# A change to a kernel

A Trainium2 kernel in Tile. Each change is traced through the code before it is run; then its result is given, and at the end why.

## The inputs

From the reference program:

~~~python
kernel_name = 'mk_adaln_ffn_d1_seqx_r4_8bed85'
~~~

The reference program's inputs, by name, type and shape:

~~~text
x: float32 [64, 64, 1024]
cond_128: float32 [64, 128]
fside_S_0: float32 [64]
L0_cond_weight: float32 [64, 16, 9]
L0_cond_c_weight: float32 [64, 128]
L0_ffn_gate: float32 [8, 16]
L0_ffn_kernel: float32 [1024, 1024]
L0_ffn_bias: float32 [1024]
L0_ffn_lora_A: float32 [16, 32, 1024]
L0_ffn_lora_B: float32 [16, 1024, 32]
L0_ffn_lora_A_shared: float32 [32, 1024]
L0_ffn_lora_B_shared: float32 [1024, 32]
~~~

## The kernel

This version passes the check below.

~~~python
from contextlib import ExitStack
import concourse.bass as bass
import concourse.tile as tile
from concourse import mybir
from concourse.masks import make_identity
from concourse._compat import with_exitstack
F32 = mybir.dt.float32
F32R = mybir.dt.float32r
ALU = mybir.AluOpType
ACTF = mybir.ActivationFunctionType
PSUM = bass.MemoryType.PSUM
P = 128
NS, C, L = 64, 64, 1024
G, CG, OG, KW = 4, 16, 16, 9
D = 1024
NB, NL, R = 8, 16, 32
NT = NS // 2
BT = NT // NB
JB = 129
CH = ((0, 352), (352, 320), (672, 352))
CA = 1
DS = 3 * R
NBIAS = 2
E = mybir.EngineType
ORDERED = (E.PE, E.SP)
AW = 8 * R
@with_exitstack
def adaln_ffn(ctx: ExitStack, tc: tile.TileContext, xt, x, tw, w0, w1, w2, la, lb, gt,
              las, lbs, cw, ct, fs, bias, out):
    nc = tc.nc
    wsrc = (w0, w1, w2)
    const = ctx.enter_context(tc.tile_pool(name="const", bufs=1))
    pcv = ctx.enter_context(tc.tile_pool(name="pcv", bufs=2, space=PSUM))
    pmm = ctx.enter_context(tc.tile_pool(name="pmm", bufs=6, space=PSUM))
    raw = ctx.enter_context(tc.tile_pool(name="raw", bufs=7))
    dram = ctx.enter_context(tc.tile_pool(name="dram", bufs=2, space=bass.MemoryType.DRAM))
    work = ctx.enter_context(tc.tile_pool(name="work", bufs=2))
    def f32(t):
        return t.bitcast(F32)
    def hi_of(dst, src):
        nc.scalar.copy(dst, src)
    def lo_of(dst, src, hi, eng=None):
        (eng or nc.vector).tensor_tensor(dst, src, f32(hi), ALU.subtract)
    xin, xsp = {}, {}
    def load(i, g=0, n=G):
        if i not in xin:
            xin[i] = work.tile([P, G, 2, JB], F32, tag="xt", name=f"xt{i}", bufs=2)
        nc.sync.dma_start(xin[i][:, g:g + n], xt[i][:, g:g + n])
    def split(i, g=0, n=G, eng=None):
        if i not in xsp:
            xsp[i] = [work.tile([P, G, 2, JB], F32R, tag=t, name=f"{t}{i}", bufs=2) for t in ("xh", "xl")]
        t, (h, l) = xin[i], xsp[i]
        s = slice(g, g + n)
        hi_of(h[:, s], t[:, s])
        lo_of(l[:, s], t[:, s], h[:, s], eng)
    th = const.tile([P, 2, G, P], F32R, name="th")
    tl = const.tile([P, 2, G, P], F32R, name="tl")
    cadd = const.tile([P, G, NS], F32, name="cadd")
    cps, zs, ysp = {}, {}, {}
    def conv(i, hf):
        h, l = xsp[i]
        ps = pcv.tile([P, 2, 2, P], F32, tag="cv", name=f"cv{i}_{hf}")
        cps[i, hf] = ps
        for gg in range(2):
            g = 2 * hf + gg
            prods = [(kt, a, b) for a, b in ((th, h), (tl, h), (th, l)) for kt in range(2)]
            for n, (kt, a, b) in enumerate(prods):
                nc.tensor.matmul(ps[:, gg], a[:, kt, g, :], b[:, g, :, kt:kt + P],
                                 start=(n == 0), stop=(n == len(prods) - 1))
    def turned(i, hf, act=False):
        if hf == 0:
            zs[i] = (work.tile([P, G, 2, P], F32, tag="v", name=f"v{i}", bufs=1),
                     work.tile([P, 8, P], F32, tag="z", name=f"z{i}", bufs=1))
        v, z = zs[i]
        g0 = 2 * hf
        ps = cps.pop((i, hf))
        if act:
            for gg in range(2):
                for n in range(2):
                    m = 2 * i + n
                    nc.scalar.activation(v[:, g0 + gg, n], ps[:, gg, n], ACTF.Identity,
                                         bias=cadd[:, g0 + gg, m:m + 1])
        else:
            c = cadd[:, g0:g0 + 2, 2 * i:2 * i + 2]
            nc.vector.tensor_tensor(v[:, g0:g0 + 2], ps, c.unsqueeze(3).to_broadcast([P, 2, 2, P]), ALU.add)
        nc.vector.transpose(
            z[:, :, hf * 64:hf * 64 + 64].rearrange("p k (m o) -> p m k o", o=OG),
            v[:, g0:g0 + 2].rearrange("p g n j -> p (g n j)"))
    def halves(i, m=0, n=P):
        if i not in ysp:
            ysp[i] = [work.tile([P, 8, P], F32R, tag=t, name=f"{t}{i}", bufs=2) for t in ("yh", "yl")]
        yh, yl = ysp[i]
        z = zs[i][1][:, :, m:m + n]
        hi_of(yh[:, :, m:m + n], z)
        lo_of(yl[:, :, m:m + n], z, yh[:, :, m:m + n])
    sar = work.tile([DS, 8, P], F32, tag="xr", name="sar", bufs=2)
    sbr = work.tile([DS, D], F32, tag="xr", name="sbr", bufs=2)
    sa = work.tile([DS, 8, P], F32R, tag="ot", name="sa", bufs=2)
    sb = work.tile([DS, D], F32R, tag="ot", name="sb", bufs=2)
    def shared(dst, src, q, eng=None):
        hi_of(dst, src)
        rows = slice(q * R, q * R + R)
        lo_of(dst[rows], src[rows], dst[rows], eng)
    wh = [const.tile([P, 8, 352], F32R, name=f"wh{c}") for c in range(3)]
    wl = [const.tile([P, 8, 352], F32R, name=f"wl{c}") for c in range(3)]
    wst = {}
    def wload(c, k0, to=None):
        wr = raw.tile([P, 2, CH[c][1]], F32, tag="st", name=f"wr{c}_{k0}") if to is None else to
        nc.sync.dma_start(wr, wsrc[c][:, k0:k0 + 2, :])
        wst[c, k0] = wr
    pf = {}
    def fmm(c, k0, pool=(pcv, "cv")):
        c0, n = CH[c]
        for k in (k0, k0 + 1):
            pf[c, k] = pool[0].tile([P, n], F32, tag=pool[1], name=f"pf{c}_{k}")
            nc.tensor.matmul(pf[c, k], sa[:, k, :], sb[:, c0:c0 + n], start=True, stop=True)
    def fold(c, k0, eng=None, fill=()):
        n = CH[c][1]
        wr = wst.pop((c, k0))
        for k in (k0, k0 + 1):
            nc.vector.tensor_tensor(wr[:, k - k0, :], wr[:, k - k0, :], pf.pop((c, k)), ALU.add)
            for w, m in fill[k - k0:k - k0 + 1]:
                mix(0, w, (m,))
        h, l = wh[c][:, k0:k0 + 2, :n], wl[c][:, k0:k0 + 2, :n]
        hi_of(h, wr)
        lo_of(l, wr, h, eng)
    lora = [const.tile([P, NL, AW], F32, name="lora_a")]
    gat = const.tile([P, NL, NB], F32, name="gat")
    def lload(w, n0, n):
        nc.sync.dma_start(lora[w][:, n0:n0 + n, :], (la, lb)[w][:, n0:n0 + n, :])
    bst = [const.tile([DS + NBIAS, D], F32R, name=f"bst{n}") for n in range(2)]
    eff = {}
    def mix(b, w, ns):
        if b not in eff:
            eff[b] = work.tile([P, 2, AW], F32, tag="eff", name=f"eff{b}", bufs=2)
        e = eff[b][:, w]
        for n in ns:
            if n == 0:
                nc.vector.tensor_scalar(e, lora[w][:, 0], gat[:, 0, b:b + 1], None, ALU.mult)
            else:
                nc.vector.scalar_tensor_tensor(e, lora[w][:, n], gat[:, n, b:b + 1], e, ALU.mult, ALU.add)
    def put_a(b):
        e = eff[b][:, 0].rearrange("p (k r) -> p k r", r=R)
        h = wh[CA][:, :, 320:352]
        hi_of(h, e)
        lo_of(wl[CA][:, :, 320:352], e, h)
    def put_b(b, q=nc.gpsimd):
        t = work.tile([P, 2, AW], F32R, tag="bhl", name=f"bhl{b}", bufs=1)
        hi_of(t[:, 0], eff[b][:, 1])
        lo_of(t[:, 1], eff[b][:, 1], t[:, 0])
        sc = dram.tile([P, 2, AW], F32, tag="bsc", name=f"bsc{b}")
        q.dma_start(sc, f32(t))
        for n, part in enumerate((0, 1, 0)):
            q.dma_start(
                f32(bst[b % 2][n * R:n * R + R, :]).rearrange("r (c d) -> r c d", d=AW),
                sc[:, part].rearrange("(c r) d -> r c d", r=R))
    axt = [const.tile([DS + NBIAS, P], F32R, name=f"axt{n}") for n in range(2)]
    ident = const.tile([P, P], F32, name="ident")
    acc, axs, xrs, ots = {}, {}, {}, {}
    def residual(i):
        xrs[i] = work.tile([P, D], F32, tag="xr", name=f"xr{i}", bufs=2)
        nc.sync.dma_start(xrs[i], x[i * P:(i + 1) * P, :])
    def product(i, c, ks=range(8)):
        yh, yl = ysp[i]
        n = CH[c][1]
        m = n + R if c == CA else n
        if ks[0] == 0:
            acc[i, c] = pmm.tile([P, 352], F32, tag="mm", name=f"mm{i}_{c}")
        ps = acc[i, c]
        for k in ks:
            for q, (a, b) in enumerate(((yh, wh), (yh, wl), (yl, wh))):
                nc.tensor.matmul(ps[:, :m], a[:, k, :], b[c][:, k, :m],
                                 start=(k == 0 and q == 0), stop=(k == 7 and q == 2))
    def lora_out(i):
        axs[i] = work.tile([P, 3, R], F32, tag="axs", name=f"axs{i}")
        nc.scalar.copy(axs[i], acc[i, CA][:, 320:352].unsqueeze(1).to_broadcast([P, 3, R]))
    def turn(i):
        pt = pcv.tile([DS, P], F32, tag="cv", name=f"pt{i}")
        nc.tensor.transpose(pt, axs.pop(i).rearrange("p a r -> p (a r)"), ident)
        at = axt[i % 2]
        hi_of(at[0:DS, :], pt)
        lo_of(at[2 * R:3 * R, :], pt[2 * R:3 * R, :], at[2 * R:3 * R, :])
    def finish(i, c):
        c0, n = CH[c]
        if i not in ots:
            ots[i] = work.tile([P, D], F32, tag="ot", name=f"ot{i}", bufs=2)
        ot, ps = ots[i], acc.pop((i, c))
        nc.tensor.matmul(ps[:, :n], axt[i % 2], bst[(i // BT) % 2][:, c0:c0 + n],
                         start=False, stop=True, skip_group_check=True)
        nc.vector.tensor_tensor(ot[:, c0:c0 + n], ps[:, :n], xrs[i][:, c0:c0 + n], ALU.add)
    def store(i, c0=0, n=D):
        nc.scalar.dma_start(out[i * P:(i + 1) * P, c0:c0 + n], ots[i][:, c0:c0 + n])
    twr = work.tile([P, 2, G, P], F32, tag="v", name="twr", bufs=1)
    cwt = work.tile([P, G, P], F32, tag="eff", name="cwt", bufs=2)
    ctt = const.tile([P, NS], F32, name="ctt")
    fst = const.tile([P, G], F32, name="fst")
    bia = const.tile([P, 8], F32, name="bia")
    bih = const.tile([P, NBIAS, 8], F32R, name="bih")
    nc.gpsimd.dma_start(ctt, ct)
    nc.gpsimd.dma_start(cwt, cw)
    nc.gpsimd.dma_start(fst, fs)
    nc.gpsimd.dma_start(gat, gt)
    nc.gpsimd.dma_start(bia, bias)
    for t in axt:
        nc.gpsimd.memset(f32(t[DS:DS + NBIAS, :]), 1.0)
    make_identity(nc, ident)
    n0 = CH[0][1]
    for g in (0, 2):
        nc.sync.dma_start(twr[:, :, g:g + 2], tw[:, :, g:g + 2])
        load(0, g, 2)
    nc.sync.dma_start(sar, las)
    nc.sync.dma_start(sbr[:, :n0], lbs[:, :n0])
    wload(0, 0)
    load(1)
    wload(0, 2)
    wload(0, 4)
    wload(0, 6)
    nc.sync.dma_start(sbr[:, n0:], lbs[:, n0:])
    for k0 in range(0, 8, 2):
        wload(2, k0)
    lload(0, 0, 8)
    lload(0, 8, 8)
    for k0 in range(0, 4, 2):
        wload(1, k0)
    load(2)
    lora.append(const.tile([P, NL, AW], F32, name="lora_b"))
    lload(1, 0, 8)
    for k0 in range(4, 8, 2):
        wload(1, k0)
    lload(1, 8, 8)
    load(3)
    pool, early = nc.gpsimd, (pmm, "mm")
    for g in (0, 2):
        s = (slice(None), slice(None), slice(g, g + 2))
        hi_of(th[s], twr[s])
        lo_of(tl[s], twr[s], th[s])
        split(0, g, 2)
    shared(sa, sar, 2)
    shared(sb[:, :n0], sbr[:, :n0], 1, pool)
    hi_of(bih[:, 0, :], bia)
    lo_of(bih[:, 1, :], bia, bih[:, 0, :])
    for t in bst:
        for n in range(NBIAS):
            nc.gpsimd.dma_start(f32(t[DS + n:DS + n + 1, :]).rearrange("o (p d) -> o p d", p=P), f32(bih[:, n, :]))
    conv(0, 0)
    pc = pmm.tile([P, G, NS], F32, tag="mm", name="pc")
    for g in range(G):
        nc.tensor.matmul(pc[:, g, :], cwt[:, g, :], ctt, start=True, stop=True)
    nc.vector.tensor_tensor(cadd, pc, fst.unsqueeze(2).to_broadcast([P, G, NS]), ALU.add)
    conv(0, 1)
    fmm(0, 0, early)
    fmm(0, 2, early)
    split(1, eng=pool)
    turned(0, 0, True)
    fold(0, 0, pool)
    turned(0, 1, True)
    conv(1, 0)
    fmm(0, 4, early)
    halves(0, 0, 64)
    halves(0, 64, 64)
    fold(0, 2)
    fold(0, 4, pool)
    conv(1, 1)
    fmm(0, 6, early)
    turned(1, 0, True)
    fold(0, 6)
    shared(sb[:, n0:], sbr[:, n0:], 1)
    turned(1, 1, True)
    product(0, 0, range(0, 2))
    fmm(2, 0, early)
    product(0, 0, range(2, 5))
    fmm(2, 2, early)
    product(0, 0, range(5, 8))
    halves(1)
    fold(2, 0, pool)
    fmm(2, 4)
    fold(2, 2, pool)
    product(1, 0, range(0, 3))
    fold(2, 4, pool, ((0, 0), (0, 1)))
    fmm(2, 6)
    product(1, 0, range(3, 6))
    fold(2, 6, None, ((0, 2), (0, 3)))
    fmm(1, 0)
    product(1, 0, range(6, 8))
    fold(1, 0, pool, ((0, 4), (0, 5)))
    product(0, 2, range(0, 3))
    fmm(1, 2)
    fold(1, 2, pool, ((0, 6), (0, 7)))
    product(0, 2, range(3, 6))
    mix(0, 0, range(8, 9))
    fmm(1, 4)
    product(0, 2, range(6, 8))
    split(2)
    fold(1, 4, pool, ((0, 9), (0, 10)))
    mix(0, 0, range(11, 12))
    product(1, 2, range(0, 2))
    fmm(1, 6)
    fold(1, 6, None, ((0, 12), (0, 13)))
    mix(0, 0, range(14, 16))
    put_a(0)
    product(1, 2, range(2, 8))
    conv(2, 0)
    conv(2, 1)
    mix(0, 1, range(0, 16))
    put_b(0, nc.sync)
    product(0, 1)
    turned(2, 0, True)
    turned(2, 1, True)
    lora_out(0)
    halves(2)
    split(3)
    residual(0)
    residual(1)
    product(1, 1)
    lora_out(1)
    turn(0)
    turn(1)
    for i in range(2, NT):
        b, q = divmod(i, BT)
        fill = []
        if b + 1 < NB and q < BT - 1:
            for n in range(NL * q // (BT - 1) if b else 0, NL * (q + 1) // (BT - 1)):
                fill += [(0, n), (1, n)]
        def filler(n):
            for w, m in fill[:n]:
                mix(b + 1, w, (m,))
            del fill[:n]
        if i + 2 < NT:
            load(i + 2)
        residual(i)
        if i + 1 < NT:
            conv(i + 1, 0)
            conv(i + 1, 1)
        if i == 2:
            for j in range(2):
                for c in (0, 2, 1):
                    finish(j, c)
            store(0)
        store(i - 1)
        if i + 1 < NT:
            turned(i + 1, 0)
            turned(i + 1, 1)
            filler(3)
            halves(i + 1)
        if i + 2 < NT:
            split(i + 2, eng=pool)
        filler(2)
        product(i, 1)
        lora_out(i)
        product(i, 0, range(0, 4))
        turn(i)
        product(i, 0, range(4, 8))
        finish(i, 1)
        finish(i, 0)
        if b + 1 < NB and q == BT - 1:
            put_a(b + 1)
        filler(len(fill))
        if b + 1 < NB and q == BT - 2:
            put_b(b + 1)
        product(i, 2)
        finish(i, 2)
    store(NT - 1)
    last = {}
    nosync = mybir.DependencyInfo(mybir.DependencyClass.NoSync, mybir.DependencyReason.DATA)
    for ins in list(nc.cur_bb.bb.instructions):
        if ins.engine in ORDERED:
            if ins.engine in last:
                tc.add_manual_dep(ins, last[ins.engine].name, nosync, reason="issue order")
            last[ins.engine] = ins
def kernel(x, cond_128, fside_S_0, L0_cond_weight, L0_cond_c_weight, L0_ffn_gate, L0_ffn_kernel,
           L0_ffn_bias, L0_ffn_lora_A, L0_ffn_lora_B, L0_ffn_lora_A_shared, L0_ffn_lora_B_shared):
    import numpy as np
    import concourse.bacc as bacc
    from concourse.bass_utils import run_bass_kernel_spmd
    f = np.float32
    x, cond, fside, w, c_w, gate, kern, bias, lo_a, lo_b, sh_a, sh_b = (
        np.asarray(a) for a in (
            x, cond_128, fside_S_0, L0_cond_weight, L0_cond_c_weight, L0_ffn_gate, L0_ffn_kernel,
            L0_ffn_bias, L0_ffn_lora_A, L0_ffn_lora_B, L0_ffn_lora_A_shared, L0_ffn_lora_B_shared))
    xp = np.zeros((NS, C, 8 * JB), f)
    xp[:, :, 4:4 + L] = x
    xt = xp.reshape(NT, 2, G, CG, JB, 8).transpose(0, 5, 3, 2, 1, 4).reshape(NT, P, G, 2, JB)
    tw = np.zeros((8, CG, 2, G, 8, OG), f)
    wg = w.reshape(G, OG, CG, KW)
    for kt in range(2):
        for ti in range(8):
            for to in range(8):
                k = 8 * kt + ti - to
                if 0 <= k < KW:
                    tw[ti, :, kt, :, to, :] = wg[:, :, :, k].transpose(2, 0, 1)
    tw = tw.reshape(P, 2, G, P)
    wk = kern.reshape(4, 32, 4, 2, D).transpose(2, 1, 0, 3, 4).reshape(P, 8, D)
    ws = [wk[:, :, c0:c0 + n] for c0, n in CH]
    la = lo_a.reshape(NL, R, 4, 32, 4, 2).transpose(4, 3, 0, 2, 5, 1).reshape(P, NL, AW)
    lb = lo_b.reshape(NL, 4, AW, R).transpose(1, 3, 0, 2).reshape(P, NL, AW)
    gt = np.broadcast_to(gate.T.reshape(1, NL, NB), (P, NL, NB))
    las = sh_a.reshape(R, 4, 32, 4, 2).transpose(0, 1, 4, 3, 2).reshape(R, D)
    las = np.concatenate([las] * 3)
    lbs = np.concatenate([sh_b.T] * 3)
    cw = np.broadcast_to(c_w.T.reshape(P, G, 1, OG), (P, G, 8, OG)).reshape(P, G, P)
    fs = np.broadcast_to(fside.reshape(G, 1, OG), (G, 8, OG)).reshape(G, P).T
    xr = x.reshape(NT, 2, G, OG, L).transpose(0, 2, 1, 3, 4).reshape(NS * C, L)
    given = [xt, xr, tw, *ws, la, lb, gt, las, lbs, cw, cond.T, fs, bias.reshape(P, 8)]
    nc = bacc.Bacc("TRN2", target_bir_lowering=False, num_devices=1)
    arrays, args = {}, []
    for n, a in enumerate(given):
        a = np.ascontiguousarray(a)
        arrays[f"in_{n}_dram"] = a
        args.append(nc.dram_tensor(f"in_{n}_dram", a.shape, mybir.dt.from_np(a.dtype), kind="ExternalInput").ap())
    args.append(nc.dram_tensor("out_0_dram", (NS * C, D), F32, kind="ExternalOutput").ap())
    with tile.TileContext(nc) as tc:
        adaln_ffn(tc, *args)
    r = run_bass_kernel_spmd(nc, [arrays], core_ids=[0])
    return np.ascontiguousarray(
        r.results[0]["out_0_dram"].reshape(NT, G, 2, OG, L).transpose(0, 2, 1, 3, 4)).reshape(NS, C, L)
~~~

## The check

Each version is built for the chip and then run in the instruction-level simulator with its race detector on. The run must end, and the outputs must be finite and agree with the reference within bounds. A version can fail by a data race, a semaphore race, a deadlock, NaN or inf, wrong values, a read of memory that it has not written, or a refusal by the build. The simulator fills memory that was never written with NaN and refuses most reads of bytes that still belong to an earlier tile. Tile gives a tile its slot at its first write; tiles of one tag take their slots in the order in which the code first writes them, while other ready work may be reordered; a deadlock over slots is found when the kernel is built.

## Change 1, to the kernel above

~~~diff
--- before.py
+++ after.py
@@ -22,7 +22,7 @@
 DS = 3 * R
 NBIAS = 2
 E = mybir.EngineType
-ORDERED = (E.PE, E.SP)
+ORDERED = (E.PE, E.DVE, E.SP)
 AW = 8 * R
 @with_exitstack
 def adaln_ffn(ctx: ExitStack, tc: tile.TileContext, xt, x, tw, w0, w1, w2, la, lb, gt,
@@ -67,7 +67,7 @@
             for n, (kt, a, b) in enumerate(prods):
                 nc.tensor.matmul(ps[:, gg], a[:, kt, g, :], b[:, g, :, kt:kt + P],
                                  start=(n == 0), stop=(n == len(prods) - 1))
-    def turned(i, hf, act=False):
+    def evac(i, hf, act=False):
         if hf == 0:
             zs[i] = (work.tile([P, G, 2, P], F32, tag="v", name=f"v{i}", bufs=1),
                      work.tile([P, 8, P], F32, tag="z", name=f"z{i}", bufs=1))
@@ -83,16 +83,23 @@
         else:
             c = cadd[:, g0:g0 + 2, 2 * i:2 * i + 2]
             nc.vector.tensor_tensor(v[:, g0:g0 + 2], ps, c.unsqueeze(3).to_broadcast([P, 2, 2, P]), ALU.add)
+    def turned(i, hf, act=None):
+        if act is not None:
+            evac(i, hf, act)
+        v, z = zs[i]
+        g0 = 2 * hf
         nc.vector.transpose(
             z[:, :, hf * 64:hf * 64 + 64].rearrange("p k (m o) -> p m k o", o=OG),
             v[:, g0:g0 + 2].rearrange("p g n j -> p (g n j)"))
-    def halves(i, m=0, n=P):
+    def halves(i, m=0, n=P, hi=True, lo=True):
         if i not in ysp:
             ysp[i] = [work.tile([P, 8, P], F32R, tag=t, name=f"{t}{i}", bufs=2) for t in ("yh", "yl")]
         yh, yl = ysp[i]
         z = zs[i][1][:, :, m:m + n]
-        hi_of(yh[:, :, m:m + n], z)
-        lo_of(yl[:, :, m:m + n], z, yh[:, :, m:m + n])
+        if hi:
+            hi_of(yh[:, :, m:m + n], z)
+        if lo:
+            lo_of(yl[:, :, m:m + n], z, yh[:, :, m:m + n])
     sar = work.tile([DS, 8, P], F32, tag="xr", name="sar", bufs=2)
     sbr = work.tile([DS, D], F32, tag="xr", name="sbr", bufs=2)
     sa = work.tile([DS, 8, P], F32R, tag="ot", name="sa", bufs=2)
@@ -114,16 +121,16 @@
         for k in (k0, k0 + 1):
             pf[c, k] = pool[0].tile([P, n], F32, tag=pool[1], name=f"pf{c}_{k}")
             nc.tensor.matmul(pf[c, k], sa[:, k, :], sb[:, c0:c0 + n], start=True, stop=True)
-    def fold(c, k0, eng=None, fill=()):
-        n = CH[c][1]
-        wr = wst.pop((c, k0))
+    def fadd(c, k0, fill=()):
+        wr = wst[c, k0]
         for k in (k0, k0 + 1):
             nc.vector.tensor_tensor(wr[:, k - k0, :], wr[:, k - k0, :], pf.pop((c, k)), ALU.add)
             for w, m in fill[k - k0:k - k0 + 1]:
                 mix(0, w, (m,))
-        h, l = wh[c][:, k0:k0 + 2, :n], wl[c][:, k0:k0 + 2, :n]
-        hi_of(h, wr)
-        lo_of(l, wr, h, eng)
+        hi_of(wh[c][:, k0:k0 + 2, :CH[c][1]], wr)
+    def flo(c, k0, eng=None):
+        n = CH[c][1]
+        lo_of(wl[c][:, k0:k0 + 2, :n], wst.pop((c, k0)), wh[c][:, k0:k0 + 2, :n], eng)
     lora = [const.tile([P, NL, AW], F32, name="lora_a")]
     gat = const.tile([P, NL, NB], F32, name="gat")
     def lload(w, n0, n):
@@ -191,28 +198,29 @@
     def store(i, c0=0, n=D):
         nc.scalar.dma_start(out[i * P:(i + 1) * P, c0:c0 + n], ots[i][:, c0:c0 + n])
     twr = work.tile([P, 2, G, P], F32, tag="v", name="twr", bufs=1)
-    cwt = work.tile([P, G, P], F32, tag="eff", name="cwt", bufs=2)
+    cwt = const.tile([P, G, OG], F32, name="cwt")
     ctt = const.tile([P, NS], F32, name="ctt")
     fst = const.tile([P, G], F32, name="fst")
     bia = const.tile([P, 8], F32, name="bia")
     bih = const.tile([P, NBIAS, 8], F32R, name="bih")
-    nc.gpsimd.dma_start(ctt, ct)
-    nc.gpsimd.dma_start(cwt, cw)
+    nc.scalar.dma_start(cwt, cw)
+    nc.scalar.dma_start(ctt, ct)
     nc.gpsimd.dma_start(fst, fs)
+    nc.gpsimd.dma_start(bia, bias)
     nc.gpsimd.dma_start(gat, gt)
-    nc.gpsimd.dma_start(bia, bias)
     for t in axt:
         nc.gpsimd.memset(f32(t[DS:DS + NBIAS, :]), 1.0)
     make_identity(nc, ident)
     n0 = CH[0][1]
-    for g in (0, 2):
-        nc.sync.dma_start(twr[:, :, g:g + 2], tw[:, :, g:g + 2])
-        load(0, g, 2)
+    nc.sync.dma_start(twr[:, :, 0:2], tw[:, :, 0:2])
+    load(0, 0, 2)
     nc.sync.dma_start(sar, las)
     nc.sync.dma_start(sbr[:, :n0], lbs[:, :n0])
+    nc.sync.dma_start(twr[:, :, 2:4], tw[:, :, 2:4])
+    load(0, 2, 2)
     wload(0, 0)
+    wload(0, 2)
     load(1)
-    wload(0, 2)
     wload(0, 4)
     wload(0, 6)
     nc.sync.dma_start(sbr[:, n0:], lbs[:, n0:])
@@ -230,82 +238,110 @@
     lload(1, 8, 8)
     load(3)
     pool, early = nc.gpsimd, (pmm, "mm")
-    for g in (0, 2):
+    def wsplit(g):
         s = (slice(None), slice(None), slice(g, g + 2))
         hi_of(th[s], twr[s])
         lo_of(tl[s], twr[s], th[s])
         split(0, g, 2)
+    cwe = work.tile([P, G, P], F32, tag="eff", name="cwe", bufs=2)
+    nc.vector.tensor_copy(cwe.rearrange("p g (t o) -> p g t o", o=OG),
+                          cwt.unsqueeze(2).to_broadcast([P, G, 8, OG]))
+    pc = pmm.tile([P, G, NS], F32, tag="mm", name="pc")
+    for g in range(G):
+        nc.tensor.matmul(pc[:, g, :], cwe[:, g], ctt, start=True, stop=True)
+    wsplit(0)
+    nc.vector.tensor_tensor(cadd, pc, fst.unsqueeze(2).to_broadcast([P, G, NS]), ALU.add)
+    conv(0, 0)
     shared(sa, sar, 2)
     shared(sb[:, :n0], sbr[:, :n0], 1, pool)
+    wsplit(2)
+    fmm(0, 0, early)
+    fmm(0, 2, early)
+    conv(0, 1)
+    evac(0, 0, True)
+    fadd(0, 0)
+    turned(0, 0)
+    flo(0, 0, pool)
+    halves(0, 0, 64, lo=False)
+    evac(0, 1)
+    split(1, eng=pool)
+    halves(0, 0, 64, hi=False)
+    turned(0, 1)
+    halves(0, 64, 64, lo=False)
+    fmm(0, 4, early)
+    fadd(0, 2)
+    halves(0, 64, 64, hi=False)
+    conv(1, 0)
+    fadd(0, 4)
+    flo(0, 2, pool)
+    fmm(0, 6, early)
+    conv(1, 1)
+    evac(1, 0, True)
+    fadd(0, 6)
+    product(0, 0, range(0, 2))
+    flo(0, 4)
+    evac(1, 1, True)
+    shared(sb[:, n0:], sbr[:, n0:], 1, pool)
+    turned(1, 0)
+    flo(0, 6, pool)
+    turned(1, 1)
+    product(0, 0, range(2, 4))
+    fmm(2, 0, early)
+    halves(1)
+    product(0, 0, range(4, 6))
+    fmm(2, 2, early)
+    fadd(2, 0)
+    flo(2, 0, pool)
+    fadd(2, 2)
+    flo(2, 2, pool)
+    product(0, 0, range(6, 8))
+    fmm(2, 4)
+    fadd(2, 4)
+    product(1, 0, range(0, 3))
+    fmm(2, 6)
+    fadd(2, 6)
+    flo(2, 4, pool)
+    product(1, 0, range(3, 6))
+    fmm(1, 0)
+    flo(2, 6)
+    fadd(1, 0, ((0, 0), (0, 1)))
+    flo(1, 0, pool)
+    mix(0, 0, (2, 3))
+    product(1, 0, range(6, 8))
+    fmm(1, 2)
+    fadd(1, 2, ((0, 4), (0, 5)))
+    flo(1, 2, pool)
+    mix(0, 0, (6, 7))
+    product(0, 2)
+    split(2, eng=pool)
+    fmm(1, 4)
+    fadd(1, 4, ((0, 8), (0, 9)))
+    flo(1, 4, pool)
+    mix(0, 0, (10, 11))
+    product(1, 2, range(0, 4))
+    fmm(1, 6)
+    fadd(1, 6, ((0, 12), (0, 13)))
+    mix(0, 0, (14,))
+    flo(1, 6)
+    mix(0, 0, (15,))
+    put_a(0)
+    product(1, 2, range(4, 8))
+    conv(2, 0)
+    conv(2, 1)
     hi_of(bih[:, 0, :], bia)
     lo_of(bih[:, 1, :], bia, bih[:, 0, :])
+    evac(2, 0, True)
+    evac(2, 1, True)
     for t in bst:
         for n in range(NBIAS):
-            nc.gpsimd.dma_start(f32(t[DS + n:DS + n + 1, :]).rearrange("o (p d) -> o p d", p=P), f32(bih[:, n, :]))
-    conv(0, 0)
-    pc = pmm.tile([P, G, NS], F32, tag="mm", name="pc")
-    for g in range(G):
-        nc.tensor.matmul(pc[:, g, :], cwt[:, g, :], ctt, start=True, stop=True)
-    nc.vector.tensor_tensor(cadd, pc, fst.unsqueeze(2).to_broadcast([P, G, NS]), ALU.add)
-    conv(0, 1)
-    fmm(0, 0, early)
-    fmm(0, 2, early)
-    split(1, eng=pool)
-    turned(0, 0, True)
-    fold(0, 0, pool)
-    turned(0, 1, True)
-    conv(1, 0)
-    fmm(0, 4, early)
-    halves(0, 0, 64)
-    halves(0, 64, 64)
-    fold(0, 2)
-    fold(0, 4, pool)
-    conv(1, 1)
-    fmm(0, 6, early)
-    turned(1, 0, True)
-    fold(0, 6)
-    shared(sb[:, n0:], sbr[:, n0:], 1)
-    turned(1, 1, True)
-    product(0, 0, range(0, 2))
-    fmm(2, 0, early)
-    product(0, 0, range(2, 5))
-    fmm(2, 2, early)
-    product(0, 0, range(5, 8))
-    halves(1)
-    fold(2, 0, pool)
-    fmm(2, 4)
-    fold(2, 2, pool)
-    product(1, 0, range(0, 3))
-    fold(2, 4, pool, ((0, 0), (0, 1)))
-    fmm(2, 6)
-    product(1, 0, range(3, 6))
-    fold(2, 6, None, ((0, 2), (0, 3)))
-    fmm(1, 0)
-    product(1, 0, range(6, 8))
-    fold(1, 0, pool, ((0, 4), (0, 5)))
-    product(0, 2, range(0, 3))
-    fmm(1, 2)
-    fold(1, 2, pool, ((0, 6), (0, 7)))
-    product(0, 2, range(3, 6))
-    mix(0, 0, range(8, 9))
-    fmm(1, 4)
-    product(0, 2, range(6, 8))
-    split(2)
-    fold(1, 4, pool, ((0, 9), (0, 10)))
-    mix(0, 0, range(11, 12))
-    product(1, 2, range(0, 2))
-    fmm(1, 6)
-    fold(1, 6, None, ((0, 12), (0, 13)))
-    mix(0, 0, range(14, 16))
-    put_a(0)
-    product(1, 2, range(2, 8))
-    conv(2, 0)
-    conv(2, 1)
-    mix(0, 1, range(0, 16))
+            nc.sync.dma_start(f32(t[DS + n:DS + n + 1, :]).rearrange("o (p d) -> o p d", p=P), f32(bih[:, n, :]))
+    mix(0, 1, range(0, 12))
+    turned(2, 0)
+    mix(0, 1, range(12, 14))
+    turned(2, 1)
+    mix(0, 1, range(14, 16))
     put_b(0, nc.sync)
     product(0, 1)
-    turned(2, 0, True)
-    turned(2, 1, True)
     lora_out(0)
     halves(2)
     split(3)
@@ -314,7 +350,6 @@
     product(1, 1)
     lora_out(1)
     turn(0)
-    turn(1)
     for i in range(2, NT):
         b, q = divmod(i, BT)
         fill = []
@@ -330,6 +365,8 @@
         residual(i)
         if i + 1 < NT:
             conv(i + 1, 0)
+            if i == 2:
+                turn(1)
             conv(i + 1, 1)
         if i == 2:
             for j in range(2):
@@ -338,8 +375,8 @@
             store(0)
         store(i - 1)
         if i + 1 < NT:
-            turned(i + 1, 0)
-            turned(i + 1, 1)
+            turned(i + 1, 0, False)
+            turned(i + 1, 1, False)
             filler(3)
             halves(i + 1)
         if i + 2 < NT:
@@ -397,7 +434,7 @@
     las = sh_a.reshape(R, 4, 32, 4, 2).transpose(0, 1, 4, 3, 2).reshape(R, D)
     las = np.concatenate([las] * 3)
     lbs = np.concatenate([sh_b.T] * 3)
-    cw = np.broadcast_to(c_w.T.reshape(P, G, 1, OG), (P, G, 8, OG)).reshape(P, G, P)
+    cw = c_w.T.reshape(P, G, OG)
     fs = np.broadcast_to(fside.reshape(G, 1, OG), (G, 8, OG)).reshape(G, P).T
     xr = x.reshape(NT, 2, G, OG, L).transpose(0, 2, 1, 3, 4).reshape(NS * C, L)
     given = [xt, xr, tw, *ws, la, lb, gt, las, lbs, cw, cond.T, fs, bias.reshape(P, 8)]
~~~

### Trace

1. The hunks, in order.
 - `ORDERED` gains `E.DVE`: a no-sync chain over vector instructions in code order.
 - `turned` splits into `evac` (tags v, z, cv) and a transpose. `halves` gains `hi`/`lo`.
 - `fold` splits into `fadd` (PSUM pf, tile wr, `wh`) and `flo` (`wl`, pops `wst`).
 - `cwt` becomes a const tile [P,4,16]; the cwt and ctt loads go to `nc.scalar`, and bia and gat swap places.
 - The SP loads are reordered: tw/xt second halves come later, `wload(0, 2)` precedes `load(1)`.
 - `wsplit` replaces a loop; `cwe` (tag eff) is a broadcast copy of cwt; `pc` moves first.
 - The prologue is re-interleaved, with bih and the bias-row DMAs late and on SP.
 - `turn(1)` moves between `conv(3, 0)` and `conv(3, 1)`; the loop calls `turned(.., False)`; the host `cw` shrinks.

2. Is the new operand `cwe` right? The host used to broadcast to (P,G,8,OG). Now `cwt.unsqueeze(2).to_broadcast([P, G, 8, OG])` is copied into `cwe.rearrange("p g (t o) -> p g t o", o=OG)`, which gives the same 128 columns per g. The tile is F32, SBUF to SBUF, on VectorE. The matmul reads `cwe[:, g]` of 128 columns against ctt [128,64], so the values equal those of the old cw.

3. Space. `const` grows by 16·4·4 = 256 bytes, so the total is summed per partition.
 - const: th+tl 8192, cadd 1024, wh+wl 67584, lora 32768, gat 512, bst 8192, axt 1024, ident 512, ctt 256, fst 16, bia 32, bih 64, cwt 256; together 120432.
 - raw: 7·2816 = 19712.
 - work: xt 8256, xh+xl 16512, v 4096, z 4096, yh+yl 16384, xr 8192, ot 8192, eff 4096, bhl 2048, axs 768; together 72640.
 - Total 212784, or 212800 with fst padded to 32 bytes. The Trainium skill's SBUF page gives 224 KiB less 16 KiB, so 212992. It fits, with very little left. Anything reserved beyond that is not in the printed lines.

4. Does every split piece get written before it is read?
 - c=0: `fadd` at 0,2,4,6; `flo(0,0)`, `flo(0,2)`, `flo(0,4)`, `flo(0,6)`. `product(0,0)` takes 0–1 after flo(0,0), 2–3 after flo(0,2), 4–5 after flo(0,4), 6–7 after flo(0,6).
 - c=2: four fadd and four flo, the last `flo(2, 6)` before `product(0, 2)`.
 - c=1: four and four, the last `flo(1, 6)` before `product(0, 1)`.
 - `wst` is read by fadd and popped only by flo, once per pair, so there is no KeyError.
 - Each fmm precedes its fadd: (0,0),(0,2) before fadd(0,0); (0,4); (0,6); (2,0),(2,2); (2,4); (2,6); (1,0) to (1,6).
 - `sb[:, n0:]` is shared before `fmm(2, 0)`.

5. Are the halves complete? For i=0, `halves(0, 0, 64, lo=False)` follows `turned(0, 0)`, and its lo call follows. `halves(0, 64, 64, ...)` gets both calls after `turned(0, 1)`, all before `product(0, 0, range(0, 2))`. `evac(0, 1)` has act=False, so VectorE reads cadd, written earlier. `zs[i]` is made by evac(i,0) before each bare `turned`: i=0, 1, 2 all hold. In the loop `False is not None`, so evac runs.

6. Are the mixes complete? With w=0: fadd(1,0) gives 0,1; then 2,3; 4,5; 6,7; 8,9; 10,11; 12,13; 14; 15. That is sixteen, in order, n=0 first, before `put_a(0)`. With w=1: 0–11, 12–13, 14–15, before `put_b(0, nc.sync)`. Every term is added once.

7. Can the vector chain plus slots make a cycle? Tag mm (6): pc, pf00, pf01, pf02, pf03, pf04 fill it. pf05 needs pc, read by the cadd add, early on VectorE. pf06 and pf07 need `fadd(0, 0)`, which needs only fmm(0,0), ahead on PE. acc(0,0) needs a further free slot, from `fadd(0, 2)`, which precedes it. pf2_0 to pf2_3 need slots of pf03 to pf06, released by fadd(0,2), (0,4), (0,6), all earlier. acc(1,0) takes a slot of pf07 or of fadd(2,*). The six accumulators are then all live until `finish`, which precedes `product(2, 1)`. No cycle.

8. Tag cv (2): cv0_0, cv0_1, cv1_0 (after evac(0,0)), cv1_1 (after evac(0,1), on VectorE before its later waits). pf2_4 and pf2_5 need evac(1,0) and evac(1,1). pf2_6 and pf2_7 need fadd(2,4); pf1_0 needs fadd(2,6); and so on to cv2_0 and cv2_1 after fadd(1,6). pt0 takes cv2_0 after evac(2,0), cv3_0 takes cv2_1 after evac(2,1). pt1 takes pt0's slot after its two readers.

9. The moved `turn(1)`: cv3_1 is written while cv3_0 is live, so it must reuse pt1. pt1's readers are `hi_of(at[0:DS, :], pt)` and the vector lo, both coded in turn(1) before conv(3,1). The next vector work, finish(0,..), comes later, so the chain does not block that lo. `finish(1, ..)` follows turn(1), so axt[1] is written.

10. SP chain against VectorE. Tag st (7): the eighth, wr2_6, waits for flo(0,0). That needs sar, sbr's first part, tw, x0 and wr0_0, all earlier on SP. VectorE before fadd(0,0) needs only those plus fst. wr1_0 needs flo(0,2), wr1_2 flo(0,4), wr1_4 flo(0,6), wr1_6 flo(2,0). None of these waits on a mix, and the first mix needs lora_a, queued after wr2_6. load(2) needs split(0), load(3) needs split(1). No loop closes.

11. The bias DMAs on SP wait for bih, whose `lo_of` sits on VectorE before `mix(0, 1, range(0, 12))`. SP items behind them are put_b(0), residual(0), residual(1), load(4) and the later ones, none needed by that lo_of. `residual(2)` waits for finish(0,*), whose inputs precede it on SP. Rows 96 and 97 are disjoint from put_b's 0–95. It is a plain F32 copy, with no cast, so it is legal on SP by the DMA page of the Trainium skill.

12. Other tags.

13. Engine legality: each new `pool` use (flo, split(2), shared) touches SBUF only, and PSUM readers stay on ScalarE and VectorE. Hazards across engines go through Tile's tracked tiles, and no manual semaphore appears.

14. Weighing: no order cycle, no missing write and no lost term was found. The riskiest new access is conv(3,1) taking pt1's bank, closed by the two reads inside `turn(1)`. The remaining doubt is the very small margin of step 3. The forecast is that the version passes.

Verdict before the run: it passes the check (chance of passing: 84 in 100).

### Result

The version passed the check.

## Why change 1 passed

A near version deadlocked:

~~~text
DeadlockException: Deadlock detected!
Tile pt1_650 (needed by I-651, InstMatmult from kernel.py::186) is waiting for a slot of tag 'cv' of pool 'pcv' (bufs=2); all of that tag's slots are held by cv3_0_624, cv3_1_637.
Tile xr2_622 (needed by I-623, InstDMACopy from kernel.py::169) is waiting for a slot of tag 'xr' of pool 'work' (bufs=2); all of that tag's slots are held by xr0_585, xr1_587.
If the tiles on a line above must be live at the same time, raise bufs= for their tag or give some of them another tag.
  line 447, in kernel: with tile.TileContext(nc) as tc:
~~~

From that version to this one:

~~~diff
--- before.py
+++ after.py
@@ -23,5 +23,5 @@
 NBIAS = 2
 E = mybir.EngineType
-ORDERED = (E.PE, E.DVE, E.SP, E.Activation, E.Pool)
+ORDERED = (E.PE, E.DVE, E.SP)
 AW = 8 * R
 @with_exitstack
@@ -204,6 +204,6 @@
     bia = const.tile([P, 8], F32, name="bia")
     bih = const.tile([P, NBIAS, 8], F32R, name="bih")
-    nc.gpsimd.dma_start(ctt, ct)
-    nc.gpsimd.dma_start(cwt, cw)
+    nc.scalar.dma_start(cwt, cw)
+    nc.scalar.dma_start(ctt, ct)
     nc.gpsimd.dma_start(fst, fs)
     nc.gpsimd.dma_start(bia, bias)
@@ -252,6 +252,4 @@
     wsplit(0)
     nc.vector.tensor_tensor(cadd, pc, fst.unsqueeze(2).to_broadcast([P, G, NS]), ALU.add)
-    hi_of(bih[:, 0, :], bia)
-    lo_of(bih[:, 1, :], bia, bih[:, 0, :])
     conv(0, 0)
     shared(sa, sar, 2)
@@ -331,4 +329,6 @@
     conv(2, 0)
     conv(2, 1)
+    hi_of(bih[:, 0, :], bia)
+    lo_of(bih[:, 1, :], bia, bih[:, 0, :])
     evac(2, 0, True)
     evac(2, 1, True)
@@ -366,7 +366,8 @@
         if i + 1 < NT:
             conv(i + 1, 0)
+            if i == 2:
+                turn(1)
             conv(i + 1, 1)
         if i == 2:
-            turn(1)
             for j in range(2):
                 for c in (0, 2, 1):
~~~

It could most easily have broken on tag `cv`, which has two slots. At i = 2 the conv tiles cv3_0 and cv3_1 and the transpose tile pt1 share it. The line that keeps it right is `turn(1)` placed between `conv(i + 1, 0)` and `conv(i + 1, 1)`. pt1 then takes pt0's slot. It is freed by the two reads inside `turn(1)`, after which cv3_1 takes it. At most two of the three tiles are live.

The near version coded `turn(1)` after both convs, and its message names exactly that: pt1 waits while cv3_0 and cv3_1 hold both slots. Those two are freed by `evac(3, 0)` and `evac(3, 1)`, vector adds that the `E.DVE` chain puts behind `turn(1)`'s own `lo_of`, which reads pt1. That closes the cycle.

The message's second line follows from the first. xr2 needs xr0's slot, and xr0 is read by `finish(0, ..)`, whose matmuls come after pt1's transpose on the PE chain.

Beside the order of first writes within tag `cv`, the cycle needs only the DVE chain, which the passing version keeps. Dropping `E.Activation` and `E.Pool` would therefore likely not have cured it (not run). The deciding rule comes from the code and the message: two slots, taken in code order of first writes.

On a chip. No chip run of this version is shown, and a pass in the simulator leaves that open.

The trace in hindsight. Step 9 decided it, with step 8's slot walk: pt1's two readers precede `conv(3, 1)`.

Step 7, "needs only fmm(0,0)", is false: `fadd(0, 0)` also reads wr0_0 and stands behind earlier vector work such as the cadd add and both wsplits. Step 10, "needs only those plus fst", is false: the `cwe` copy needs cwt, and pc needs ctt, both loaded from `nc.scalar`. Neither omission opens a cycle.

Step 3's bytes recount to 212784, or 212800 padded, against about 208 KiB. The pass settles the doubt about the margin.

To carry over. When a change chains an engine's instructions in code order, walk each small PSUM tag by first writes. For each tile waiting for a slot, check that the read freeing that slot is not chained behind a read of the waiting tile itself.
